# A change to a kernel

A Trainium2 kernel in raw Bass. Each change is traced through the code before it is run; then its result is given, and at the end why.

## The inputs

From the reference program:

~~~python
kernel_name = 'mk_cond_seq_d1_seqx_r4_e2ad25'
~~~

The reference program's inputs, by name, type and shape:

~~~text
x: float32 [2, 1024, 256]
itok_B_34_63: int32 [2]
fside_Bx16xSxS_0: float32 [2, 16, 1024, 1024]
mask_Bx1xSxS_bk0: bool [2, 1, 1024, 1024]
L0_cond_W_ada: float32 [256, 512]
L0_cond_b_ada: float32 [512]
L0_cond_Wq: float32 [256, 256]
L0_cond_bq: float32 [256]
L0_cond_Wk: float32 [256, 256]
L0_cond_bk: float32 [256]
L0_cond_Wv: float32 [256, 256]
L0_cond_bv: float32 [256]
L0_cond_Wo: float32 [256, 256]
L0_cond_bo: float32 [256]
L0_cond_W1: float32 [256, 1024]
L0_cond_b1: float32 [1024]
L0_cond_W2: float32 [1024, 256]
L0_cond_b2: float32 [256]
L0_cond_g2: float32 [256]
L0_cond_beta2: float32 [256]
~~~

## The kernel

This version passes the check below. Parts that the changes do not touch are left out, as marked.

~~~python
import math
from contextlib import ExitStack
import numpy as np
import concourse.bass as bass
from concourse import mybir
P = 128
B, S, D, H, F = 2, 1024, 256, 16, 1024
HD = D // H
U = B * H
T = S // P
DC = D // P
FC = F // P
HALF = T // 2
GT = 4
GN = GT * P
NG = S // GN
QK = 2 * DC
LOTS = ((0, 0, GT), (0, GT, T), (1, 0, T))
LEAD = 2
VW = 32
QUADS = 4
QW = S // QUADS
PARTS = 3
Q_STACK = ((0, 0, 3), (3, 0, 3), (6, 0, 2))
K_STACK = ((0, 0, 2), (2, 0, 2), (4, 0, 3), (7, 2, 3))
STACK_LOADS = 16 * (len(Q_STACK) + len(K_STACK))
RESIDUES = 4
QK_BANKS = (2, 3, 6)
MASK_LOTS = ((1, 1, 2, 1), (1, 1, 1, 0), (1, 1, 2, 1), (1, 1, 0, 1))
STAGED = 4
EPS = 1e-5
MASKED = -3.0e38
NO_KEY = 1.5e38
PE_MASKED = (6,)
POOL_MASKED = [t for t in range(T) if t not in PE_MASKED]
ACT_TILES = (2, 5)
PT_BANKS = (4, 5, 7)
ACT_SAVES = [(t, half) for t in range(T) for half in range(2 if t in ACT_TILES else 1)]
DVE_SAVES = [(t, 1) for t in range(T) if t not in ACT_TILES]
MAGIC = 1.5 * 2.0**23
# ... lines 41 to 43 left out
PI_BELOW = 3.1415925
# ... lines 45 to 49 left out
ALU = mybir.AluOpType
ACT = mybir.ActivationFunctionType
def layer_kernel(nc, a, out):
    q_parts = nc.dram_tensor("q_parts", (B, PARTS, HD, H, S), BF16, kind="Internal").ap()
    k_parts = nc.dram_tensor("k_parts", (B, PARTS, HD, H, S), BF16, kind="Internal").ap()
    x1_dram = nc.dram_tensor("x1_dram", (B, S, D), F32, kind="Internal").ap()
    ctx = ExitStack()
    with ctx:
        def sb(name, shape, dt=F32):
            return ctx.enter_context(nc.sbuf_tensor(name, shape, dt))
        def sem(name):
            return ctx.enter_context(nc.semaphore(name))
        def as_row(name, n):
            return a[name].rearrange("(o n) -> o n", o=1).broadcast_to([P, n])
        def as_columns(name):
            return a[name].rearrange("(c p) -> p c", p=P)
        def as_chunks(name):
            return a[name].rearrange("(c p) n -> p c n", p=P)
        early = ctx.enter_context(ExitStack())
        def early_sb(name, shape, dt=F32):
            return early.enter_context(nc.sbuf_tensor(name, shape, dt))
        ident, ident_bf = sb("ident", [P, P]), sb("ident_bf", [P, P], BF16)
        v_all = sb("v_all", [P, U, T, HD])
        ctx_all = sb("ctx_all", [P, B, T, D])
        q_st = sb("q_st", [P, 2, S], BF16)
        k_st = sb("k_st", [P, 2, S], BF16)
        v_st = sb("v_st", [P, 2, T, VW])
        raw_ctx = sb("raw_ctx", [P, QW])
        neg_max = sb("neg_max", [P, 2, T])
        inv_sum = sb("inv_sum", [P, QW // P, QUADS])
        cols = sb("cols", [P, 2 * FC + 2 * DC])
        t_i, t_bf = sb("t_i", [P, B], I32), sb("t_bf", [P, B], BF16)
        w_o = early_sb("w_o", [P, DC, D])
        w_1 = early_sb("w_1", [P, DC, F])
        w_2 = early_sb("w_2", [P, FC, D])
        neg_mask = early_sb("neg_mask", [P, B, T, S], BF16)
        ring = early_sb("ring", [P, T, S])
        big = early_sb("big", [P, 2, T, S])
        b_o_row = early_sb("b_o_row", [P, D])
        odd_parts = early_sb("odd_parts", [P, QK, PARTS, GN], BF16)
        banks = ctx.enter_context(nc.psum_tensor("banks", [P, 8, 512], F32))
        big_words = big[:, :, :, :].rearrange("p a t s -> p (a t s)")
        taken = [0]
        def carve(*shape, dt=F32):
            n = int(np.prod(shape)) // {U8: 4, BF16: 2}.get(dt, 1)
            flat = big_words[:, taken[0]:taken[0] + n]
            taken[0] += n
            assert taken[0] <= 2 * T * S
            if dt != F32:
                flat = flat.bitcast(dt)
            if len(shape) == 1:
                return flat
            names = "abc"[:len(shape)]
            sizes = dict(zip(names[1:], shape[1:]))
            return flat.rearrange(f"p ({' '.join(names)}) -> p {' '.join(names)}", **sizes)
        def over(row, n):
            return row.rearrange("p (o k) -> p o k", o=1).broadcast_to([P, n, row.shape[-1]])
        x1 = ctx_all
        mask_u8 = [carve(T, S, dt=U8) for _ in range(B)]
        w_q, w_k, w_v = (carve(DC, D) for _ in range(3))
        w_ada = carve(DC, 2 * D)
        w_q_by_dim, w_k_by_dim = (w_ada[:, c, :].rearrange("p (k n) -> p k n", k=DC) for c in range(DC))
        mod = carve(B, 2 * D)
        silu_wide = carve(DC * B, P)
        assert taken[0] == T * S
        qk_parts = [carve(QK, PARTS, GN, dt=BF16), odd_parts]
        xT = [carve(DC, GN) for _ in range(NG)]
        residue = [carve(GN) for _ in range(RESIDUES)]
        idle_tile = odd_parts[:, 0, 0, :]
        b_v = carve(D)
        b_ada = carve(2 * D)
        small = carve(32)
        freqs, b_q, b_k, b_qs = small[:, 0:1], small[:, 1:3], small[:, 3:5], small[:, 5:7]
        t_f, t_q, t_hi, t_lo = small[:, 8:10], small[:, 10:12], small[:, 12:14], small[:, 14:16]
        angle, turns, silu, e_neg = small[:, 16:20], small[:, 20:24], small[:, 24:28], small[:, 28:32]
        stats = carve(B, T, 6)
        mean_var = carve(B, T, 2)
        rstd = carve(B, T)
        consts_in, w_in, ffn_w_in = sem("consts_in"), sem("w_in"), sem("ffn_w_in")
        x_in_ready = [sem(f"x_in_ready{b}") for b in range(B)]
        x1_b_o_ready, x1_saved = sem("x1_b_o_ready"), sem("x1_saved")
        early_in, w_ada_in, b_ada_in = sem("early_in"), sem("w_ada_in"), sem("b_ada_in")
        idle_set = sem("idle_set")
        mask_in, mask_done = [sem(f"mask_in{b}") for b in range(B)], sem("mask_done")
        angle_ready, sin_ready, en_ready = sem("angle_ready"), sem("sin_ready"), sem("en_ready")
        silu_ready, ada_ready = sem("silu_ready"), sem("ada_ready")
        var_ready, std_ready, x1_ready = sem("var_ready"), sem("std_ready"), sem("x1_ready")
        xT_ready, xT_saved = sem("xT_ready"), sem("xT_saved")
        qk_ready, by_dim_ready = sem("qk_ready"), sem("by_dim_ready")
        part1_ready, residue_ready, part2_ready = sem("part1_ready"), sem("residue_ready"), sem("part2_ready")
        part3_ready = [sem(f"part3_ready_{engine}") for engine in ("dve", "pool")]
        parts_saved = [[sem(f"parts_saved{s}_{n}") for n in range(QK)] for s in range(2)]
        v_ready, v_saved, b_qs_ready = sem("v_ready"), sem("v_saved"), sem("b_qs_ready")
        dve_step, pool_step, fixed_ready = sem("dve_step"), sem("pool_step"), sem("fixed_ready")
        bias_in = [sem(f"bias_in{t}") for t in range(T)]
        shifted = sem("shifted")
# ... lines 146 to 150 left out
        def load_bias(sp, u, t):
            sp.dma_start(ring[:, t, :], a["bias"][u, t * P:(t + 1) * P, :]).then_inc(bias_in[t], 16)
        def load_stacks(sp, u, parity):
            for src, dst, stack in ((q_parts, q_st, Q_STACK), (k_parts, k_st, K_STACK)):
                for slot, first, end in stack:
                    rows = slice(slot * HD, (slot + end - first) * HD)
                    sp.dma_start(dst[rows, parity, :],
                                 src[bass.ds(u // H, 1), first:end, :, bass.ds(u % H, 1), :]
                                 .rearrange("b a d h s -> (b a d) (h s)"))\
                      .then_inc(stacks_in[parity], 16)
        def stored_parts(groups):
            return 16 * groups
        def by_dim_columns(name):
            return a[name].rearrange("(h c d) -> d h c", c=DC, d=HD // DC)
        def wait_third(engine, m):
            by_pool = m // QK == B * NG - 1
            engine.wait_ge(part3_ready[by_pool], (m % QK if by_pool else m) + 1)
        def b_qk(n):
            return (b_qs, b_k)[n // DC][:, n % DC:n % DC + 1]
        early_loads = [(t_i[:, :], as_row("itok", B)), (freqs, a["freqs"].rearrange("(p o) -> p o", o=1))]
        const_loads = [
            (ident[:, :], a["ident"]), (b_q, by_dim_columns("bq")),
            (b_k, by_dim_columns("bk")), (b_v, as_row("bv", D)), (b_o_row[:, :], as_row("bo", D)),
        ]
        b_1, b_1s = cols[:, 0:FC], cols[:, FC:2 * FC]
        g_2, beta_2 = cols[:, 2 * FC:2 * FC + DC], cols[:, 2 * FC + DC:]
        ffn_loads = [
            (w_o[:, :, :], as_chunks("Wo")), (w_1[:, :, :], as_chunks("W1")), (w_2[:, :, :], as_chunks("W2")),
            (b_1, as_columns("b1")),
            (g_2, as_columns("g2")), (beta_2, as_columns("beta2")),
        ]
        def project_v(pe, k):
            for i in range(2):
                pe.wait_ge(v_saved, 2 * k + i + 1)
                for j in range(2):
                    t = 2 * i + j
                    for kc in range(DC):
                        last = nc.tensor.matmul(banks[:, 4 + i, j * D:(j + 1) * D],
                                                xT[k % 2][:, kc, t * P:(t + 1) * P], w_v[:, kc, :],
                                                start=(kc == 0), stop=(kc == DC - 1))
                last.then_inc(v_ready, 1)
        def save_v(dve, k):
            b, g = divmod(k, NG)
            for i in range(2):
                dve.wait_ge(v_ready, 2 * k + i + 1)
                kt = g * GT + 2 * i
                nc.vector.tensor_tensor(
                    v_all[:, b * H:(b + 1) * H, kt:kt + 2, :].rearrange("p h t d -> p t h d"),
                    banks[:, 4 + i, :].rearrange("p (t h d) -> p t h d", t=2, h=H),
                    over(b_v, 2).rearrange("p t (h d) -> p t h d", h=H),
                    ALU.add).then_inc(v_saved, 1)
        def wait_apart(engine, *waits):
            targets = [(semaphore, engine.to_reg(value)) for semaphore, value in waits]
            engine.wait_ge(consts_in, 16 * len(const_loads))
            for semaphore, register in targets:
                engine.wait_ge(semaphore, register)
        def scores(pe, u, parity, t, b):
# ... lines 208 to 211 left out
            if t in PE_MASKED:
                for c in range(S // 512):
                    nc.tensor.matmul(banks[:, s + c, :], ident_bf[:, :],
                                     neg_mask[:, b, t, c * 512:(c + 1) * 512], start=True, stop=False)
            for c in range(S // 512):
                last = nc.tensor.matmul(banks[:, s + c, :], q_st[:, parity, t * P:(t + 1) * P],
                                        k_st[:, parity, c * 512:(c + 1) * 512],
                                        start=t not in PE_MASKED, stop=True)
            last.then_inc(scores_ready, 1)
        def shift(dve, u, parity, t):
            s = 2 * (t % 2)
            if t in PE_MASKED:
                in_ring = (bias_in[t], 16 * u + 16)
            else:
                in_ring = (masked, len(POOL_MASKED) * u + POOL_MASKED.index(t) + 1)
            wait_apart(dve, (scores_ready, T * u + t + 1), in_ring)
            nc.vector.tensor_tensor_reduce(
                out=ring[:, t, :], in0=banks[:, s:s + 2, :].rearrange("p b n -> p (b n)"),
                in1=ring[:, t, :], scale=-1.0, scalar=NO_KEY, op0=ALU.add, op1=ALU.min,
                accum_out=neg_max[:, parity, t:t + 1]).then_inc(shifted, 1)
        def exponentials(act, u, parity, t):
            act.wait_ge(shifted, LEAD + T * u + t + 1)
            act.activation(ring[:, t, :], ring[:, t, :], ACT.Exp, scale=-1.0,
                           bias=neg_max[:, parity, t:t + 1]).then_inc(probs_ready, 1)
        block = ctx.enter_context(nc.Block())
        @block.sync
        def _(sp):
            for dst, src in early_loads:
                sp.dma_start(dst, src, allow_slow_non_contiguous=True).then_inc(early_in, 16)
            def load_x(b):
                sp.dma_start(x1[:, b, :, :], a["x"][b, :, :].rearrange("(t p) d -> p t d", p=P))\
                  .then_inc(x_in_ready[b], 16)
            def load_mask(b):
                sp.dma_start(mask_u8[b], a["mask"][b, :, :].rearrange("(t p) k -> p t k", p=P))\
                  .then_inc(mask_in[b], 16)
            load_x(0)
            sp.dma_start(w_ada, as_chunks("W_ada")).then_inc(w_ada_in, 16)
            sp.dma_start(b_ada, as_row("b_ada", 2 * D), allow_slow_non_contiguous=True).then_inc(b_ada_in, 16)
            for w, name in ((w_q, "Wq"), (w_k, "Wk"), (w_v, "Wv")):
                sp.dma_start(w, as_chunks(name)).then_inc(w_in, 16)
            for dst, src in const_loads:
                sp.dma_start(dst, src, allow_slow_non_contiguous=True).then_inc(consts_in, 16)
            load_x(1)
            load_mask(0)
            load_mask(1)
            def store_x1(k):
                b, g = divmod(k, NG)
                sp.wait_ge(x1_b_o_ready, k + 1)
                sp.dma_start(x1_dram[b, g * GN:(g + 1) * GN, :].rearrange("(c p) d -> p c d", p=P),
                             x1[:, b, g * GT:(g + 1) * GT, :]).then_inc(x1_saved, 16)
            for k in range(B * NG):
                b, g = divmod(k, NG)
                if k == NG:
                    for s in range(2):
                        for n in range(QK):
                            sp.wait_ge(parts_saved[s][n], stored_parts(NG // 2))
                    load_stacks(sp, 0, 0)
                if k == NG + 1:
                    load_stacks(sp, 1, 1)
                    store_x1(k)
                for n in range(QK):
                    if k == B * NG - 1:
                        sp.wait_ge(pt_ready[1], T + n + 1)
                        load_bias(sp, 1, n)
                    wait_third(sp, QK * k + n)
                    dst = (q_parts, k_parts)[n // DC]
                    dims = slice(n % DC * (HD // DC), (n % DC + 1) * (HD // DC))
                    sp.dma_start(dst[b, :, dims, :, g * GN:(g + 1) * GN].rearrange("a d h s -> (d h) a s"),
                                 qk_parts[k % 2][:, n, :, :]).then_inc(parts_saved[k % 2][n], 16)
                    if n == 1 and k < B * NG - 1:
                        store_x1(k)
        @block.gpsimd
        def _(pool):
            pool.memset(idle_tile, 0.0).then_inc(idle_set, 1)
            pool.memset(v_st[:, :, :, :], 0.0).then_inc(pool_step, 1)
            pool.wait_ge(pool_step, 1)
            pool.memset(v_st[:, :, :, HD:HD + 1], 1.0)
            pool.wait_ge(consts_in, 16 * len(const_loads))
            pool.tensor_copy(ident_bf[:, :], ident[:, :]).then_inc(fixed_ready, 1)
            pool.wait_ge(x1_ready, NG)
            for dst, src in ffn_loads:
                pool.dma_start(dst, src, allow_slow_non_contiguous=True).then_inc(ffn_w_in, 16)
        @block.scalar
        def _(act):
            act.wait_ge(angle_ready, 1)
            act.activation(silu, angle, ACT.Sin).then_inc(sin_ready, 1)
            act.wait_ge(sin_ready, 1)
            act.activation(e_neg, silu, ACT.Exp, scale=-1.0).then_inc(en_ready, 1)
            def deviation(lot):
                b, first, end = LOTS[lot]
                act.wait_ge(var_ready, lot + 1)
                act.activation(rstd[:, b, first:end], mean_var[:, b, first:end, 1], ACT.Sqrt)\
                   .then_inc(std_ready, 1)
            deviation(0)
            act.wait_ge(w_in, 16 * 3)
            act.wait_ge(ada_ready, B)
            act.activation(w_q_by_dim.rearrange("p k (d h) -> p k d h", h=H),
                           w_q.rearrange("p k (h d) -> p k d h", h=H), ACT.Copy, scale=HD ** -0.5)\
              .then_inc(by_dim_ready, 1)
            act.activation(w_k_by_dim.rearrange("p k (d h) -> p k d h", h=H),
                           w_k.rearrange("p k (h d) -> p k d h", h=H), ACT.Copy).then_inc(by_dim_ready, 1)
            def copy_xT(k):
                act.wait_ge(xT_ready, k + 1)
                for c in range(DC):
                    act.activation(xT[k % 2][:, c, :], banks[:, c, :], ACT.Copy).then_inc(xT_saved, 1)
            def convert_masks(k, lot):
                first = sum(map(sum, MASK_LOTS[:k])) + sum(MASK_LOTS[k][:lot])
                for i in range(first, first + MASK_LOTS[k][lot]):
                    if i % T == 0:
                        act.wait_ge(mask_in[i // T], 16)
                    act.activation(neg_mask[:, i // T, i % T, :], mask_u8[i // T][:, i % T, :], ACT.Copy,
                                   scale=MASKED).then_inc(mask_done, 1)
            def second_part(k, n):
                m = QK * k + n
                act.wait_ge(residue_ready, len(QK_BANKS) + m + 1)
                act.activation(qk_parts[k % 2][:, n, 1, :], residue[m % RESIDUES], ACT.Copy)\
                   .then_inc(part2_ready, 1)
            assert sum(map(sum, MASK_LOTS)) == T * B
            deviation(1)
            copy_xT(0)
            act.wait_ge(b_qs_ready, 1)
            for k in range(B * NG):
                b, g = divmod(k, NG)
                for n in range(QK):
                    act.wait_ge(qk_ready, QK * k + n + 1)
                    if k >= 2:
                        act.wait_ge(parts_saved[k % 2][n], stored_parts(k // 2))
                    act.activation(qk_parts[k % 2][:, n, 0, :], banks[:, QK_BANKS[(QK * k + n) % len(QK_BANKS)], :], ACT.Identity,
                                   bias=b_qk(n)).then_inc(part1_ready, 1)
                    if n > 0:
                        second_part(k, n - 1)
                    if k == B * NG - 1 and n == 2:
                        exponentials(act, 0, 0, 0)
                    if 0 < n < QK - 1:
                        convert_masks(k, n - 1)
                if k + 1 < B * NG:
                    copy_xT(k + 1)
                convert_masks(k, 2)
                second_part(k, QK - 1)
                if k == 0:
                    deviation(2)
# ... lines 353 to 359 left out
        def _(dve):
            steps = [0]
            def step(instruction):
                instruction.then_inc(dve_step, 1)
                steps[0] += 1
                dve.wait_ge(dve_step, steps[0])
# ... lines 366 to 368 left out
            dve.wait_ge(early_in, 16 * len(early_loads))
            step(nc.vector.tensor_copy(t_f, t_i[:, :]))
            step(nc.vector.tensor_scalar(t_q, t_f, 0.01, None, ALU.mult))
            step(nc.vector.tensor_copy(t_bf[:, :], t_q))
            step(nc.vector.tensor_tensor(t_lo, t_q, t_bf[:, :], ALU.subtract))
            step(nc.vector.scalar_tensor_tensor(t_hi, t_bf[:, :], -100.0, t_f, ALU.mult, ALU.add))
            step(nc.vector.scalar_tensor_tensor(t_hi, t_lo, -100.0, t_hi, ALU.mult, ALU.add))
            step(nc.vector.scalar_tensor_tensor(t_q, t_hi, 0.01, t_q, ALU.mult, ALU.add))
            for c in range(DC):
                step(nc.vector.tensor_scalar(angle[:, c * B:(c + 1) * B], t_q, 4000.0, freqs,
                                             ALU.mult, ALU.mult))
            step(nc.vector.tensor_scalar(turns, angle, 1 / (2 * math.pi), None, ALU.mult))
            step(nc.vector.tensor_scalar(turns[:, B:], turns[:, B:], 0.25, None, ALU.add))
            step(nc.vector.tensor_scalar(turns, turns, MAGIC, None, ALU.add))
            step(nc.vector.tensor_scalar(turns, turns, -MAGIC, None, ALU.add))
            for part in (TWO_PI_1, TWO_PI_2, TWO_PI_3):
                step(nc.vector.scalar_tensor_tensor(angle, turns, -part, angle, ALU.mult, ALU.add))
            step(nc.vector.tensor_scalar(angle[:, B:], angle[:, B:], math.pi / 2, None, ALU.add))
            nc.vector.tensor_scalar(angle, angle, PI_BELOW, -PI_BELOW, ALU.min, ALU.max)\
              .then_inc(angle_ready, 1)
            def moments(b, tiles):
                dve.wait_ge(x_in_ready[b], 16)
                for t in tiles:
                    last = nc.vector.bn_stats(stats[:, b, t, :], x1[:, b, t, :])
                return last
            def variance(lot):
                b, first, end = LOTS[lot]
                for t in range(first, end):
                    last = nc.vector.bn_aggr(mean_var[:, b, t, :], stats[:, b, t, :])
                step(last)
                nc.vector.tensor_scalar(mean_var[:, b, first:end, 1], mean_var[:, b, first:end, 1], EPS, None,
                                        ALU.add).then_inc(var_ready, 1)
            step(moments(0, range(GT)))
            dve.wait_ge(en_ready, 1)
            step(nc.vector.tensor_scalar(e_neg, e_neg, 1.0, None, ALU.add))
            step(nc.vector.reciprocal(e_neg, e_neg))
            step(nc.vector.tensor_tensor(silu, silu, e_neg, ALU.mult))
            nc.vector.tensor_copy(silu_wide, silu.rearrange("p (c o) -> p c o", o=1)
                                  .broadcast_to([P, DC * B, P])).then_inc(silu_ready, 1)
            variance(0)
            step(moments(0, range(GT, T)))
            def modulation(b):
                dve.wait_ge(ada_ready, b + 1)
                dve.wait_ge(b_ada_in, 16)
                step(nc.vector.tensor_tensor(mod[:, b, :], banks[:, 6 + b, :], b_ada, ALU.add))
                step(nc.vector.tensor_scalar(mod[:, b, 0:D], mod[:, b, 0:D], 1.0, None, ALU.add))
            def invert_deviation(lot):
                b, first, end = LOTS[lot]
                dve.wait_ge(std_ready, lot + 1)
                step(nc.vector.reciprocal(rstd[:, b, first:end], rstd[:, b, first:end]))
            def scale_x1(k):
                b, g = divmod(k, NG)
                for t in range(g * GT, (g + 1) * GT):
                    last = nc.vector.scalar_tensor_tensor(
                        x1[:, b, t, :], x1[:, b, t, :], mean_var[:, b, t, 0:1], mod[:, b, 0:D],
                        ALU.subtract, ALU.mult)
                step(last)
            def shift_x1(k):
                b, g = divmod(k, NG)
                for t in range(g * GT, (g + 1) * GT):
                    last = nc.vector.scalar_tensor_tensor(
                        x1[:, b, t, :], x1[:, b, t, :], rstd[:, b, t:t + 1], mod[:, b, D:2 * D],
                        ALU.mult, ALU.add)
                last.then_inc(x1_ready, 1)
            def third_part(k, n):
                m = QK * k + n
                dve.wait_ge(part2_ready, m + 1)
                nc.vector.tensor_tensor(qk_parts[k % 2][:, n, 2, :], residue[m % RESIDUES],
                                        qk_parts[k % 2][:, n, 1, :], ALU.subtract).then_inc(part3_ready[0], 1)
            invert_deviation(0)
            modulation(0)
            scale_x1(0)
            shift_x1(0)
            variance(1)
            dve.wait_ge(consts_in, 16 * len(const_loads))
            nc.vector.tensor_scalar(b_qs, b_q, HD ** -0.5, None, ALU.mult).then_inc(b_qs_ready, 1)
            for k in range(B * NG):
                b, g = divmod(k, NG)
                if k == 0:
                    invert_deviation(1)
                    scale_x1(1)
                    shift_x1(1)
                elif k < B * NG - 1:
                    scale_x1(k + 1)
                for n in range(QK):
                    m = QK * k + n
                    dve.wait_ge(part1_ready, m + 1)
                    if m >= RESIDUES:
                        wait_third(dve, m - RESIDUES)
                    nc.vector.scalar_tensor_tensor(residue[m % RESIDUES], banks[:, QK_BANKS[m % len(QK_BANKS)], :], b_qk(n),
                                                   qk_parts[k % 2][:, n, 0, :], ALU.add, ALU.subtract)\
                      .then_inc(residue_ready, 1)
                    if k < B * NG - 1 and n > 0:
                        third_part(k, n - 1)
                    if k == 0 and n < 2:
                        step(moments(1, range(n * GT, n * GT + GT)))
                    if k == 0 and n == 2:
                        variance(2)
# ... lines 467 to 471 left out
                if k < B * NG - 1:
                    third_part(k, QK - 1)
                if k == 0:
                    modulation(1)
                    invert_deviation(2)
        @block.tensor
        def _(pe):
            pe.sem_inc(xT_saved, DC)
            def idle_matmuls(count):
                for _ in range(count):
                    nc.tensor.matmul(banks[:, 5, :], idle_tile[:, 0:P], idle_tile, start=True, stop=True)
            pe.wait_ge(idle_set, 1)
            pe.wait_ge(early_in, 16 * len(early_loads))
            idle_matmuls(18)
            pe.wait_ge(silu_ready, 1)
            pe.wait_ge(w_ada_in, 16)
            for i in range(B):
                for c in range(DC):
                    last = nc.tensor.matmul(banks[:, 6 + i, :], silu_wide[:, c * B + i, :], w_ada[:, c, :],
                                            start=(c == 0), stop=(c == DC - 1))
                last.then_inc(ada_ready, 1)
            idle_matmuls(8)
            pe.wait_ge(consts_in, 16 * len(const_loads))
            def transpose_x1(k):
                b, g = divmod(k, NG)
                pe.wait_ge(x1_ready, k + 1)
                pe.wait_ge(xT_saved, DC * k + DC)
                for c in range(DC):
                    for i in range(GT):
                        last = nc.tensor.transpose(banks[:, c, i * P:(i + 1) * P],
                                                   x1[:, b, g * GT + i, c * P:(c + 1) * P], ident[:, :])
                last.then_inc(xT_ready, 1)
            transpose_x1(0)
            idle_matmuls(4)
            pe.wait_ge(w_in, 16 * 3)
            for k in range(B * NG):
                for n in range(QK):
                    w, c = (w_q_by_dim, w_k_by_dim)[n // DC], n % DC
                    if k == 0 and n % DC == 0:
                        pe.wait_ge(by_dim_ready, n // DC + 1)
                    pe.wait_ge(residue_ready, QK * k + n + 1)
                    for kc in range(DC):
                        if n == 0:
                            pe.wait_ge(xT_saved, DC + DC * k + kc + 1)
                        last = nc.tensor.matmul(banks[:, QK_BANKS[(QK * k + n) % len(QK_BANKS)], :], w[:, kc, c * P:(c + 1) * P],
                                                xT[k % 2][:, kc, :], start=(kc == 0), stop=(kc == DC - 1))
                    last.then_inc(qk_ready, 1)
                    if k == B * NG - 1 and n == 1:
# ... lines 520 to 532 left out
        def pt_bank(half, t):
            return PT_BANKS[(2 * t + half) % 3]
        def wait_half_saved(pe, u, t, half):
            saves, saved = (ACT_SAVES, act_saved) if (t, half) in ACT_SAVES else (DVE_SAVES, dve_saved)
            pe.wait_ge(saved, len(saves) * (u + 1) + saves.index((t, half)) + 1)
        def wait_bank_free(pe, u, t, half):
            if 2 * t + half >= 3:
                wait_half_saved(pe, u, *divmod(2 * t + half - 3, 2))
            else:
                last = max(g for g in range(2 * T) if g % 3 == 2 * t + half)
                wait_half_saved(pe, u - 1, *divmod(last, 2))
        def save_raw(act, u):
            act.wait_ge(pv_done, u + 3)
            act.wait_ge(back_ready, u + 1)
            act.activation(raw_ctx[:, :], banks[:, 6, 0:QW], ACT.Copy).then_inc(raw_saved, 1)
        def back(pe, u):
            pe.wait_ge(raw_saved, u + 2)
            pe.wait_ge(ctx_stored, u + 1)
            for i in range(QW // P):
                last = nc.tensor.transpose(banks[:, 6, i * P:(i + 1) * P],
                                           raw_ctx[:, i * P:(i + 1) * P], ident[:, :])
            last.then_inc(back_ready, 1)
        def invert_sums(dve, u):
            dve.wait_ge(back_ready, u + 2)
            nc.vector.reciprocal(inv_sum[:, :, :], out_back[:, :, :, HD]).then_inc(inv_ready, 1)
        def normalise(dve, u):
            dve.wait_ge(inv_ready, u + 1)
            dst = ctx_all[:, bass.ds(u // H, 1), :, bass.ds((u % H) * HD, HD)]\
                .rearrange("p o (j i) d -> p (o i) j d", i=QW // P)
            nc.vector.tensor_tensor(
                dst, out_back[:, :, :, 0:HD],
                inv_sum[:, :, :].rearrange("p i (j o) -> p i j o", o=1)
                .broadcast_to([P, QW // P, QUADS, HD]),
                ALU.mult).then_inc(ctx_stored, 1)
        def transpose_ctx(pe, k):
            b, g = divmod(k, NG)
            for c in range(DC):
                for i in range(GT):
                    last = nc.tensor.transpose(banks[:, DC * g + c, i * P:(i + 1) * P],
                                               ctx_all[:, b, g * GT + i, c * P:(c + 1) * P], ident[:, :])
            last.then_inc(ctxT_ready, 1)
        def head_pairs(engine, first, end, emit):
            assert first % 2 == 0 and end % 2 == 0
            with engine.Fori(0, (end - first) // 2) as i:
                for parity in range(2):
                    emit(2 * i + first + parity, parity)
        @block.sync
        def _(sp):
            def head(u, parity, ahead=True, first=0):
                for t in range(first, T):
                    sp.wait_ge(pt_ready[1], T + T * u - T + t + 1)
                    load_bias(sp, u, t)
                    if t == 5 and ahead:
                        sp.wait_ge(scores_ready, T * u)
                        load_stacks(sp, u + 1, 1 - parity)
            head(1, 1, first=QK)
            for s in range(2):
                for n in range(QK):
                    sp.wait_ge(parts_saved[s][n], stored_parts(NG * B // 2))
            head_pairs(sp, 2, U - 2, head)
            head(U - 2, 0)
            head(U - 1, 1, ahead=False)
        @block.gpsimd
        def _(pool):
            def mask(u, t):
                pool.wait_ge(bias_in[t], 16 * u + 16)
                pool.tensor_tensor(
                    ring[:, t, :], ring[:, t, :],
                    neg_mask[:, bass.ds(u // H, 1), t, :].rearrange("p o k -> p (o k)"),
                    ALU.add).then_inc(masked, 1)
            def head(u, parity):
                for t in POOL_MASKED:
                    mask(u, t)
            for i in range(B * NG):
                b, g = divmod(i, NG)
                pool.wait_ge(xT_ready, i + 1)
                rows = x1[:, b, g * GT:(g + 1) * GT, :]
                pool.tensor_tensor(rows, rows, over(b_o_row[:, :], GT), ALU.add).then_inc(x1_b_o_ready, 1)
            k = B * NG - 1
            for i, t in enumerate(POOL_MASKED):
                pool.wait_ge(mask_done, t + 1)
                mask(0, t)
                n = i - (len(POOL_MASKED) - 1 - QK)
                if 0 <= n < QK:
                    pool.wait_ge(part2_ready, QK * k + n + 1)
                    pool.tensor_tensor(qk_parts[k % 2][:, n, 2, :], residue[(QK * k + n) % RESIDUES],
                                       qk_parts[k % 2][:, n, 1, :], ALU.subtract).then_inc(part3_ready[1], 1)
            head(1, 1)
            head_pairs(pool, 2, H, head)
            pool.wait_ge(mask_done, T * B)
            head_pairs(pool, H, U, head)
        @block.vector
        def _(dve):
            def head(u, parity, normalises=True, ahead=True):
                for t in range(T):
                    if t == 0:
                        dve.wait_ge(pv_done, u + 1)
                    if t + LEAD < T:
                        shift(dve, u, parity, t + LEAD)
                    elif ahead:
                        shift(dve, u + 1, 1 - parity, t + LEAD - T)
                    if t == 0 and normalises:
                        invert_sums(dve, u - 2)
                    if t not in ACT_TILES:
                        dve.wait_ge(pt_ready[1], T + T * u + t + 1)
                        nc.vector.tensor_copy(pts[parity][:, HALF:T, t * P:(t + 1) * P],
                                              banks[:, pt_bank(1, t), :].rearrange("p (k q) -> p k q", k=HALF))\
                          .then_inc(dve_saved, 1)
                    if t == 0 and normalises:
                        normalise(dve, u - 2)
# ... lines 643 to 646 left out
            head(1, 1, normalises=False)
            dve.wait_ge(x1_saved, 16 * NG * B)
            head_pairs(dve, 2, U - 2, head)
            head(U - 2, 0)
# ... lines 651 to 654 left out
        def _(act):
            def head(u, parity, saves=True, ahead=True):
                for t in range(T):
                    if t + 1 < T:
                        exponentials(act, u, parity, t + 1)
                    elif ahead:
                        exponentials(act, u + 1, 1 - parity, 0)
                    if t == 0:
                        act.wait_ge(pv_done, u + 1)
                        if saves:
                            save_raw(act, u - 2)
                    if t == 4:
                        act.activation(
                            v_st[:, parity, :, 0:HD],
                            v_all[:, bass.ds(u, 1), :, :].rearrange("p o t d -> p (o t) d"),
                            ACT.Copy).then_inc(v_staged, 1)
                    for half in range(2 if t in ACT_TILES else 1):
                        act.wait_ge(pt_ready[half], T * half + T * u + t + 1)
                        act.activation(pts[parity][:, half * HALF:(half + 1) * HALF, t * P:(t + 1) * P],
                                       banks[:, pt_bank(half, t), :].rearrange("p (k q) -> p k q", k=HALF),
                                       ACT.Copy).then_inc(act_saved, 1)
# ... lines 676 to 684 left out
        def _(pe):
            def transposes(u, t):
                pe.wait_ge(probs_ready, T * u + t + 1)
                for half in range(2):
                    wait_bank_free(pe, u, t, half)
                    for k in range(HALF):
                        kt = half * HALF + k
                        last = nc.tensor.transpose(banks[:, pt_bank(half, t), k * P:(k + 1) * P],
                                                   ring[:, t, kt * P:(kt + 1) * P], ident[:, :])
                    last.then_inc(pt_ready[half], 1)
            def values(u, parity, kt):
# ... lines 696 to 705 left out
                if kt == T - 1:
                    last.then_inc(pv_done, 1)
            def head(u, parity, b, ahead=True, before=2):
                for t in range(T):
                    if t + LEAD < T:
                        scores(pe, u, parity, t + LEAD, b)
                    elif ahead:
                        scores(pe, u + 1, 1 - parity, t + LEAD - T, b)
                    transposes(u, t)
                    if t == 0 and before >= 2:
                        back(pe, u - 2)
                    if before >= 1 and t % 2:
                        values(u - 1, 1 - parity, t - 1)
                        values(u - 1, 1 - parity, t)
            pe.sem_inc(pt_ready[1], T)
            pe.sem_inc(pv_done, 2)
            pe.sem_inc(back_ready, 1)
            pe.wait_ge(residue_ready, len(QK_BANKS) + QK * NG * B)
            scores(pe, 0, 0, 1, 0)
            pe.wait_ge(v_saved, 2 + 2 * NG * B)
# ... lines 726 to 777 left out
        GROUPS = B * NG
        UP_BANKS = 4
        EXACT = ((0, 0), (0, 1), (1, 0))
        def proj_bank(k, i):
            return (4, 5, 7, 6, 7, 6, 4, 5)[2 * k + i]
        def xn_bank(k, c):
            return (4, 4, 0, 2)[k] + c
        def of_batch(tensor, b, first, n):
            return tensor[:, bass.ds(b, 1), first:first + n, :].rearrange("p o t d -> p (o t) d")
        @block.sync
        def _(sp):
            sp.wait_ge(x1_saved, 16 * NG * B)
            for b in range(B):
                sp.wait_ge(v_staged, H * (b + 1))
# ... lines 792 to 794 left out
            sp.wait_ge(masked, len(POOL_MASKED) * U)
            sp.dma_start(b_2, as_row("b2", D)).then_inc(rows_in, 16)
            with sp.Fori(0, B) as b:
                for g in range(NG):
# ... lines 799 to 805 left out
        def _(pool):
            def add_b_2(k):
                x2_g = x2[:, k // NG, (k % NG) * GT:(k % NG + 1) * GT, :]
                pool.wait_ge(xn_ready, k + 1)
                pool.tensor_tensor(x2_g, x2_g, over(b_2, GT), ALU.add).then_inc(x2_biased, 1)
            def split_gated(b):
                for g in range(NG):
                    for f in range(FC):
                        pool.wait_ge(gated_hi_ready, FC * NG * b + FC * g + f + 1)
                        pool.tensor_tensor(gated_lo[g][:, f, :], unsplit[:, f % STAGED, :],
                                           gated_hi[g][:, f, :].bitcast(F32), ALU.subtract)\
                            .then_inc(gated_split, 1)
# ... lines 818 to 836 left out
            def copy_ctxT(k):
                act.wait_ge(ctxT_ready, k + 1)
                for c in range(DC):
                    i = DC * (k % NG) + c
                    act.activation(ctxT_hi[:, i, :], banks[:, i, :], ACT.Copy).then_inc(ctxT_hi_ready, 1)
            def deviation_x2(k):
                act.wait_ge(var3_ready, k + 1)
                act.activation(rstd3[:, GT * k:GT * (k + 1)], mean_var3[:, GT * k:GT * (k + 1), 1],
                               ACT.Sqrt).then_inc(std3_ready, 1)
            def normalise_x2(k):
                b = k // NG
                act.wait_ge(shift3_ready, k + 1)
                for t in range(GT * k, GT * (k + 1)):
                    last = act.activation(xn[:, b, t - b * T, :], x2[:, b, t - b * T, :], ACT.Identity,
                                          scale=rstd3[:, t:t + 1], bias=shift3[:, t:t + 1])
                last.then_inc(xn_ready, 1)
            def copy_hT(k):
                act.wait_ge(hT_ready, k + 1)
                for c in range(DC):
                    i = DC * (k % NG) + c
                    if k > 0:
                        act.wait_ge(hT_split, DC * (k - 1) + c + 1)
                    for dst in (unsplit[:, 2 + c, :], hT_hi[k // NG][:, i, :]):
                        last = act.activation(dst, banks[:, xn_bank(k, c), :], ACT.Identity,
                                              scale=g_2[:, c:c + 1], bias=beta_2[:, c:c + 1])
                    last.then_inc(hT_saved, 1)
            def split_weight(hi, w):
                act.activation(hi[:, :, :], w[:, :, :], ACT.Copy).then_inc(w_hi_ready, 1)
            def sigmoid(b, n):
                done = FC * NG * b + n
                act.wait_ge(up_ready, done + 1)
                act.wait_ge(gated_ready, UP_BANKS + done - 2 + 1)
                act.activation(sig[:, n % 2, :], banks[:, n % UP_BANKS, :], ACT.Sigmoid, scale=1.702,
                               bias=b_1s[:, n % FC:n % FC + 1]).then_inc(sig_ready, 1)
            def high_part(b, n):
                g, f = divmod(n, FC)
                act.wait_ge(gated_ready, UP_BANKS + FC * NG * b + n + 1)
                act.activation(gated_hi[g][:, f, :], unsplit[:, f % STAGED, :], ACT.Copy)\
                   .then_inc(gated_hi_ready, 1)
            def activate(b, first=0):
                for n in range(first, NG * FC + 1):
                    if n < NG * FC:
                        sigmoid(b, n)
                    if n > 0:
                        high_part(b, n - 1)
# ... lines 882 to 912 left out
        def _(dve):
            steps = [0]
            def step(instruction):
                instruction.then_inc(dve_step3, 1)
                steps[0] += 1
                dve.wait_ge(dve_step3, steps[0])
            def split_ctxT(k):
                for c in range(DC):
                    i = DC * (k % NG) + c
                    dve.wait_ge(ctxT_hi_ready, DC * k + c + 1)
                    nc.vector.tensor_tensor(ctxT_lo[:, i, :], banks[:, i, :], ctxT_hi[:, i, :].bitcast(F32),
                                            ALU.subtract).then_inc(ctxT_lo_ready, 1)
            def add_proj(k, i):
                b, g = divmod(k, NG)
# ... lines 927 to 929 left out
                nc.vector.tensor_tensor(
                    pair, banks[:, proj_bank(k, i), :].rearrange("p (c d) -> p c d", c=2), pair,
                    ALU.add).then_inc(x2_ready, 1)
                dve.wait_ge(x2_ready, 4 + 2 * k + i + 1)
                for c in range(2):
# ... lines 935 to 937 left out
            def variance_x2(k):
                for t in range(GT * k, GT * (k + 1)):
                    last = nc.vector.bn_aggr(mean_var3[:, t, :], stats3[:, t, :])
                step(last)
                variance = mean_var3[:, GT * k:GT * (k + 1), 1]
                nc.vector.tensor_scalar(variance, variance, EPS, None, ALU.add).then_inc(var3_ready, 1)
            def shift_x2(k):
                dve.wait_ge(std3_ready, k + 1)
                root = rstd3[:, GT * k:GT * (k + 1)]
                step(nc.vector.reciprocal(root, root))
                nc.vector.scalar_tensor_tensor(shift3[:, GT * k:GT * (k + 1)],
                                               mean_var3[:, GT * k:GT * (k + 1), 0], -1.0, root,
                                               ALU.mult, ALU.mult).then_inc(shift3_ready, 1)
            dve.sem_inc(gated_ready, UP_BANKS)
            dve.sem_inc(x2_ready, 4)
# ... lines 953 to 956 left out
            def split_hT(k):
                for c in range(DC):
                    i = DC * (k % NG) + c
                    dve.wait_ge(hT_saved, DC * k + c + 1)
                    nc.vector.tensor_tensor(hT_lo[k // NG][:, i, :], unsplit[:, 2 + c, :],
                                            hT_hi[k // NG][:, i, :].bitcast(F32), ALU.subtract)\
                      .then_inc(hT_split, 1)
            def gate(b, g, late_sums, first=0, end=FC):
                for f in range(first, end):
                    n = FC * NG * b + FC * g + f
                    dve.wait_ge(gated_split, n + 1)
                    dve.wait_ge(sig_ready, 2 + n + 1)
                    nc.vector.scalar_tensor_tensor(unsplit[:, f % STAGED, :], banks[:, f % UP_BANKS, :],
                                                   b_1[:, f:f + 1], sig[:, f % 2, :],
                                                   ALU.add, ALU.mult).then_inc(gated_ready, 1)
                    if f in late_sums:
                        add_proj(NG + g, late_sums.index(f))
            def add_down(b, g):
                dve.wait_ge(x2_biased, NG * b + g + 1)
                for i in range(2):
                    dve.wait_ge(down_ready, 2 * NG * b + 2 * g + i + 1)
                    pair = x2[:, b, g * GT + 2 * i:g * GT + 2 * i + 2, :]
                    nc.vector.tensor_tensor(
                        pair, banks[:, UP_BANKS + i, :].rearrange("p (c d) -> p c d", c=2), pair,
                        ALU.add).then_inc(y_ready, 1)
            nc.vector.tensor_scalar(b_1s, b_1, 1.702, None, ALU.mult).then_inc(b_1s_ready, 1)
            split_ctxT(0)
            split_ctxT(1)
# ... lines 985 to 1032 left out
            def transpose_xn(k):
                b, g = divmod(k, NG)
                pe.wait_ge(xn_ready, k + 1)
                for c in range(DC):
                    for i in range(GT):
                        last = nc.tensor.transpose(banks[:, xn_bank(k, c), i * P:(i + 1) * P],
                                                   xn[:, b, g * GT + i, c * P:(c + 1) * P], ident[:, :])
                last.then_inc(hT_ready, 1)
# ... lines 1041 to 1099 left out
_INS = {
# ... lines 1101 to 1106 left out
def kernel(**inputs):
# ... lines 1108 to 1116 left out
    aps = {n: nc.dram_tensor(f"in_{n}", v.shape, mybir.dt.from_np(v.dtype), kind="ExternalInput").ap()
           for n, v in arrays.items()}
    out = nc.dram_tensor("out_x", (B, S, D), F32, kind="ExternalOutput").ap()
# ... lines 1120 to 1123 left out
~~~

## The check

Each version is built for the chip and then run in the instruction-level simulator with its race detector on. The run must end, and the outputs must be finite and agree with the reference within bounds. A version can fail by a data race, a semaphore race, a deadlock, NaN or inf, wrong values, a read of memory that it has not written, or a refusal by the build. The simulator fills memory that was never written with NaN and refuses most reads of bytes that still belong to an earlier tile.

## Change 1, to the kernel above

~~~diff
--- before.py
+++ after.py
@@ -86,6 +86,7 @@
         ring = early_sb("ring", [P, T, S])
         big = early_sb("big", [P, 2, T, S])
         b_o_row = early_sb("b_o_row", [P, D])
+        w_by_dim = early_sb("w_by_dim", [P, 2, DC, D])
         odd_parts = early_sb("odd_parts", [P, QK, PARTS, GN], BF16)
         banks = ctx.enter_context(nc.psum_tensor("banks", [P, 8, 512], F32))
         big_words = big[:, :, :, :].rearrange("p a t s -> p (a t s)")
@@ -108,7 +109,7 @@
         mask_u8 = [carve(T, S, dt=U8) for _ in range(B)]
         w_q, w_k, w_v = (carve(DC, D) for _ in range(3))
         w_ada = carve(DC, 2 * D)
-        w_q_by_dim, w_k_by_dim = (w_ada[:, c, :].rearrange("p (k n) -> p k n", k=DC) for c in range(DC))
+        w_q_by_dim, w_k_by_dim = (w_by_dim[:, i, :, :] for i in range(2))
         mod = carve(B, 2 * D)
         silu_wide = carve(DC * B, P)
         assert taken[0] == T * S
@@ -116,8 +117,10 @@
         xT = [carve(DC, GN) for _ in range(NG)]
         residue = [carve(GN) for _ in range(RESIDUES)]
         idle_tile = odd_parts[:, 0, 0, :]
+        b_o_wide = residue[RESIDUES - 1][:, 0:DC * P].rearrange("p (c m) -> p c m", c=DC)
         b_v = carve(D)
         b_ada = carve(2 * D)
+        b_o_cols = carve(DC)
         small = carve(32)
         freqs, b_q, b_k, b_qs = small[:, 0:1], small[:, 1:3], small[:, 3:5], small[:, 5:7]
         t_f, t_q, t_hi, t_lo = small[:, 8:10], small[:, 10:12], small[:, 12:14], small[:, 14:16]
@@ -127,9 +130,11 @@
         rstd = carve(B, T)
         consts_in, w_in, ffn_w_in = sem("consts_in"), sem("w_in"), sem("ffn_w_in")
         x_in_ready = [sem(f"x_in_ready{b}") for b in range(B)]
-        x1_b_o_ready, x1_saved = sem("x1_b_o_ready"), sem("x1_saved")
+        x1_saved = sem("x1_saved")
         early_in, w_ada_in, b_ada_in = sem("early_in"), sem("w_ada_in"), sem("b_ada_in")
         idle_set = sem("idle_set")
+        b_o_in, b_ada_ready, b_o_wide_ready = sem("b_o_in"), sem("b_ada_ready"), sem("b_o_wide_ready")
+        b_o_qk_ready, b_o_v_ready = sem("b_o_qk_ready"), sem("b_o_v_ready")
         mask_in, mask_done = [sem(f"mask_in{b}") for b in range(B)], sem("mask_done")
         angle_ready, sin_ready, en_ready = sem("angle_ready"), sem("sin_ready"), sem("en_ready")
         silu_ready, ada_ready = sem("silu_ready"), sem("ada_ready")
@@ -170,7 +175,7 @@
         early_loads = [(t_i[:, :], as_row("itok", B)), (freqs, a["freqs"].rearrange("(p o) -> p o", o=1))]
         const_loads = [
             (ident[:, :], a["ident"]), (b_q, by_dim_columns("bq")),
-            (b_k, by_dim_columns("bk")), (b_v, as_row("bv", D)), (b_o_row[:, :], as_row("bo", D)),
+            (b_k, by_dim_columns("bk")), (b_v, as_row("bv", D)), (b_o_cols, as_columns("bo")),
         ]
         b_1, b_1s = cols[:, 0:FC], cols[:, FC:2 * FC]
         g_2, beta_2 = cols[:, 2 * FC:2 * FC + DC], cols[:, 2 * FC + DC:]
@@ -247,6 +252,7 @@
             load_x(0)
             sp.dma_start(w_ada, as_chunks("W_ada")).then_inc(w_ada_in, 16)
             sp.dma_start(b_ada, as_row("b_ada", 2 * D), allow_slow_non_contiguous=True).then_inc(b_ada_in, 16)
+            sp.dma_start(b_o_row[:, :], as_row("bo", D), allow_slow_non_contiguous=True).then_inc(b_o_in, 16)
             for w, name in ((w_q, "Wq"), (w_k, "Wk"), (w_v, "Wv")):
                 sp.dma_start(w, as_chunks(name)).then_inc(w_in, 16)
             for dst, src in const_loads:
@@ -256,7 +262,7 @@
             load_mask(1)
             def store_x1(k):
                 b, g = divmod(k, NG)
-                sp.wait_ge(x1_b_o_ready, k + 1)
+                sp.wait_ge(x1_ready, k + 1)
                 sp.dma_start(x1_dram[b, g * GN:(g + 1) * GN, :].rearrange("(c p) d -> p c d", p=P),
                              x1[:, b, g * GT:(g + 1) * GT, :]).then_inc(x1_saved, 16)
             for k in range(B * NG):
@@ -286,7 +292,13 @@
             pool.memset(v_st[:, :, :, :], 0.0).then_inc(pool_step, 1)
             pool.wait_ge(pool_step, 1)
             pool.memset(v_st[:, :, :, HD:HD + 1], 1.0)
+            pool.wait_ge(b_ada_in, 16)
+            pool.wait_ge(b_o_in, 16)
+            pool.tensor_tensor(b_ada[:, D:2 * D], b_ada[:, D:2 * D], b_o_row[:, :], ALU.add)\
+                .then_inc(b_ada_ready, 1)
             pool.wait_ge(consts_in, 16 * len(const_loads))
+            pool.tensor_copy(b_o_wide, b_o_cols.rearrange("p (c o) -> p c o", o=1).broadcast_to([P, DC, P]))\
+                .then_inc(b_o_wide_ready, 1)
             pool.tensor_copy(ident_bf[:, :], ident[:, :]).then_inc(fixed_ready, 1)
             pool.wait_ge(x1_ready, NG)
             for dst, src in ffn_loads:
@@ -304,7 +316,6 @@
                    .then_inc(std_ready, 1)
             deviation(0)
             act.wait_ge(w_in, 16 * 3)
-            act.wait_ge(ada_ready, B)
             act.activation(w_q_by_dim.rearrange("p k (d h) -> p k d h", h=H),
                            w_q.rearrange("p k (h d) -> p k d h", h=H), ACT.Copy, scale=HD ** -0.5)\
               .then_inc(by_dim_ready, 1)
@@ -409,7 +420,7 @@
             step(moments(0, range(GT, T)))
             def modulation(b):
                 dve.wait_ge(ada_ready, b + 1)
-                dve.wait_ge(b_ada_in, 16)
+                dve.wait_ge(b_ada_ready, 1)
                 step(nc.vector.tensor_tensor(mod[:, b, :], banks[:, 6 + b, :], b_ada, ALU.add))
                 step(nc.vector.tensor_scalar(mod[:, b, 0:D], mod[:, b, 0:D], 1.0, None, ALU.add))
             def invert_deviation(lot):
@@ -441,13 +452,18 @@
             shift_x1(0)
             variance(1)
             dve.wait_ge(consts_in, 16 * len(const_loads))
-            nc.vector.tensor_scalar(b_qs, b_q, HD ** -0.5, None, ALU.mult).then_inc(b_qs_ready, 1)
+            dve.wait_ge(b_o_qk_ready, 1)
+            nc.vector.tensor_tensor(b_k, b_k, banks[:, 4, D + DC:D + 2 * DC], ALU.subtract)
+            nc.vector.scalar_tensor_tensor(b_qs, b_q, HD ** -0.5, banks[:, 4, D:D + DC], ALU.mult, ALU.subtract)\
+              .then_inc(b_qs_ready, 1)
             for k in range(B * NG):
                 b, g = divmod(k, NG)
                 if k == 0:
                     invert_deviation(1)
                     scale_x1(1)
                     shift_x1(1)
+                    dve.wait_ge(b_o_v_ready, 1)
+                    step(nc.vector.tensor_tensor(b_v, b_v, banks[:, 5, 0:D], ALU.subtract))
                 elif k < B * NG - 1:
                     scale_x1(k + 1)
                 for n in range(QK):
@@ -490,8 +506,14 @@
                     last = nc.tensor.matmul(banks[:, 6 + i, :], silu_wide[:, c * B + i, :], w_ada[:, c, :],
                                             start=(c == 0), stop=(c == DC - 1))
                 last.then_inc(ada_ready, 1)
-            idle_matmuls(8)
             pe.wait_ge(consts_in, 16 * len(const_loads))
+            pe.wait_ge(by_dim_ready, 2)
+            for n in range(QK):
+                w, c = (w_q_by_dim, w_k_by_dim)[n // DC], n % DC
+                for kc in range(DC):
+                    last = nc.tensor.matmul(banks[:, 4, D + n:D + n + 1], w[:, kc, c * P:(c + 1) * P],
+                                            b_o_cols[:, kc:kc + 1], start=(kc == 0), stop=(kc == DC - 1))
+            last.then_inc(b_o_qk_ready, 1)
             def transpose_x1(k):
                 b, g = divmod(k, NG)
                 pe.wait_ge(x1_ready, k + 1)
@@ -502,8 +524,12 @@
                                                    x1[:, b, g * GT + i, c * P:(c + 1) * P], ident[:, :])
                 last.then_inc(xT_ready, 1)
             transpose_x1(0)
-            idle_matmuls(4)
             pe.wait_ge(w_in, 16 * 3)
+            pe.wait_ge(b_o_wide_ready, 1)
+            for kc in range(DC):
+                last = nc.tensor.matmul(banks[:, 5, 0:D], b_o_wide[:, kc, :], w_v[:, kc, :],
+                                        start=(kc == 0), stop=(kc == DC - 1))
+            last.then_inc(b_o_v_ready, 1)
             for k in range(B * NG):
                 for n in range(QK):
                     w, c = (w_q_by_dim, w_k_by_dim)[n // DC], n % DC
@@ -603,11 +629,7 @@
             def head(u, parity):
                 for t in POOL_MASKED:
                     mask(u, t)
-            for i in range(B * NG):
-                b, g = divmod(i, NG)
-                pool.wait_ge(xT_ready, i + 1)
-                rows = x1[:, b, g * GT:(g + 1) * GT, :]
-                pool.tensor_tensor(rows, rows, over(b_o_row[:, :], GT), ALU.add).then_inc(x1_b_o_ready, 1)
+            pool.wait_ge(x1_ready, B * NG)
             k = B * NG - 1
             for i, t in enumerate(POOL_MASKED):
                 pool.wait_ge(mask_done, t + 1)
~~~

### Trace

1. Hunks in order.
- `w_by_dim` [P,2,2,256] F32 is added to early SBUF, and `w_q_by_dim`/`w_k_by_dim` move off `w_ada` onto it.
- `b_o_wide` is a view of `residue[3][:, 0:256]`; `b_o_cols` is a 2-word carve.
- `x1_b_o_ready` goes; `b_o_in`, `b_ada_ready`, `b_o_wide_ready`, `b_o_qk_ready`, `b_o_v_ready` come.
- `const_loads` loads `b_o_cols` instead of `b_o_row`, which gets its own DMA on `b_o_in`.
- `store_x1` waits on `x1_ready`.
- Pool adds `b_o_row` into `b_ada[:, D:2D]` and fills `b_o_wide`.
- ACT loses `wait_ge(ada_ready, B)`; `modulation` waits on `b_ada_ready`.
- DVE corrects `b_k`, `b_qs` from bank 4 and `b_v` from bank 5.
- PE drops two idle groups and adds matmuls into banks 4 and 5.
- Pool's four x1 additions become `wait_ge(x1_ready, B * NG)`.

2. Space in `big`. First half: masks 4096 words, three weights 1536, `w_ada` 1024, `mod` 1024, `silu_wide` 512 = 8192, so the assert holds. Second half: 3072 + 2048 + 2048 + 256 + 512 + 2 + 32 + 96 + 32 + 16 = 8114, at most 8192. The carve fits.

3. Space in SBUF, bytes per partition. Identities 768, `v_all` 16384, `ctx_all` 16384, `q_st` and `k_st` 8192, `v_st` 2048, `raw_ctx` 1024, small tensors 188: 44988. Early: 2048 + 8192 + 8192 + 32768 + 32768 + 65536 + 1024 + 12288 = 162816. Together 207804; with 4096 more, 211900. The usable space is about 208 KiB, about 212,800 bytes, so about 900 bytes remain, and rounding the few small tensors costs under 100. Lines 146 to 150 are left out; the printed allocations fit.

4. Is the algebra right? `mod[:, b, D:2D]` now contains shift + b_ada + b_o, so `shift_x1` yields x1 + b_o, which is what the removed Pool loop stored. Projection then gives W'(x1 + b_o), needing W'b_o subtracted. For q, `b_q * HD**-0.5 - banks[:, 4, D:D+DC]` uses the already scaled `w_q_by_dim`. For k, columns D+2..D+3 come from n = 2, 3. Output row m of column n is by-dim column c*128+m, the same order as `b_qk(n)`. For v, `b_o_wide[:, kc, m]` = b_o[kc*128+p] for every m, so every row of bank 5 is b_o·Wv in ordinary column order, matching `b_v`. `as_columns` gives b_o[c*128+p], matching the chunks of `as_chunks`. Values agree up to fp32 rounding.

5. Who writes `b_ada` and `b_o_row` before the Pool addition? Two DMAs; Pool waits for 16 on each own semaphore. DVE reads `b_ada` only after `b_ada_ready` 1, which that addition raises. The `b_ada_in` wait removed from DVE is therefore carried by Pool.

6. `w_by_dim` is written by ACT after `w_in` 48. The dropped `ada_ready` wait protected `w_ada`, whose bytes are no longer overwritten. PE waits `by_dim_ready` 2 before its first read; the later waits for 1 and 2 in the k = 0 loop are already met.

7. Bank 4. PE writes columns 256..259 in four complete groups. Each `start=True` clears written-bits over the bank, not data, as the Trainium skill's PSUM page states, and no earlier group accumulates again. DVE reads after `b_o_qk_ready` 1. Could `project_v(0)` overwrite D:2D, or collide on the bank, before DVE reads? Its call is left out. In the printed loop, PE at k=0, n=3 waits `residue_ready` 4; with the initial three, consistent with `len(QK_BANKS)`, that needs DVE's residue 0, which comes after both bias corrections and the `b_v` step. A projection issued after the n loop is thus ordered. Between these points the printed PE writes go to banks 0, 1, 5, 2, 3, 6.

8. Bank 5. `idle_matmuls(18)` precedes the new matmuls on PE, whose matmuls complete in order. DVE reads after `b_o_v_ready`. The same n=3 wait stands before a later projection into bank 5.

9. `b_o_wide` shares bytes with `residue[3]`. Pool writes it after `consts_in` 80, PE waits `b_o_wide_ready`, DVE waits `b_o_v_ready` before the n loop, and `residue[3]` is first written at m=3. Pool to PE to DVE is a closed chain. `residue[2]` and below do not overlap it.

10. Legality. The `b_k` subtraction and the `b_qs` form each have one PSUM input, fp32. Pool touches only SBUF. The matmuls are fp32, K=128, M=128, with N=1 or N=256, within one bank. `b_o_cols[:, kc:kc+1]` is 4-byte aligned.

11. Is `b_k` visible in time? It carries no increment, but `b_qs` follows it in the strict FIFO Vector queue. ACT waits `b_qs_ready` before the loop and first uses `b_k` at n=2. DVE uses it after several `step` waits on later instructions. The vector page warns of stale same-engine reads only between neighbours with no semaphore or operation between. `b_k` and `b_qs` do not depend on each other, and `b_v` is closed by its `step`.

12. Deadlock walk. Pool: DMA waits, `b_ada_ready`, `b_o_wide_ready`; nothing from PE. ACT: `deviation(0)` needs DVE `variance(0)`, then `by_dim_ready` 2 needs `w_in`. PE: ada, then `by_dim_ready`, then `b_o_qk_ready`. DVE: `modulation(0)`, x1 group 0, `variance(1)`, then waits `b_o_qk_ready`, already reachable. PE transposes group 0 and gives `b_o_v_ready`; DVE meanwhile needs only ACT's `deviation(1)`, issued before `copy_xT(0)`. No cycle appears.

13. Removed Pool loop. Its waits `xT_ready` 1..4 let Pool overwrite x1 after the transpose; there is no overwrite now. Pool's `mask(0, t)` still waits `mask_done` and `bias_in`; its third parts wait `part2_ready`, which is behind ACT's `parts_saved` wait. `store_x1(k)` waits `x1_ready` k+1, raised after the last instruction of `shift_x1(k)`. At k=3 SP needs 4; the shift for k+1 on DVE lies partly in left-out lines but supplied `transpose_x1(3)` before. DMA and PE both only read x1. `ctx_all` is overwritten after DVE's `x1_saved` 64. `x1_ready` has DVE as its only printed source.

14. Forecast. No fault was found in the printed lines. The riskiest new access is DVE's read of banks 4 and 5 against the V projection; `pe.wait_ge(residue_ready, QK * k + n + 1)` at n=3 closes it. The narrow SBUF margin, about 900 bytes, is the remaining risk. The version is expected to pass.

Verdict before the run: it passes the check (chance of passing: 86 in 100).

### Result

The version passed the check.

## Why change 1 passed

A near version failed with a data race:

~~~text
PsumBankConflict: PSUM bank conflict (core 0): DVE READ(banks) and the earlier PE WRITE(banks) both use PSUM bank 4, partitions 0-31, and nothing orders them: the earlier instruction is PE instruction #40 and engine DVE is only synchronized with PE instructions through #30.
Prior Instruction I-590 :  PE Matmult out=[dt.float32@banks_set+2048:[[4096, 128], [1, 256]]] in=[dt.float32@big_set+5376:[[16384, 128], [1, 256]], dt.float32@big_set+14976:[[16384, 128], [1, 128]]] start_tensor_calc=False stop_tensor_calc=True tile_size=(128, 128) tile_position=(0, 0)  update:S[b_o_v_ready]++1
[cut]
~~~

From that version to this one:

~~~diff
--- before.py
+++ after.py
@@ -464,5 +464,5 @@
                     shift_x1(1)
                     dve.wait_ge(b_o_v_ready, 1)
-                    step(nc.vector.tensor_tensor(b_v, b_v, banks[:, 4, 0:D], ALU.subtract))
+                    step(nc.vector.tensor_tensor(b_v, b_v, banks[:, 5, 0:D], ALU.subtract))
                 elif k < B * NG - 1:
                     scale_x1(k + 1)
@@ -528,5 +528,5 @@
             pe.wait_ge(b_o_wide_ready, 1)
             for kc in range(DC):
-                last = nc.tensor.matmul(banks[:, 4, 0:D], b_o_wide[:, kc, :], w_v[:, kc, :],
+                last = nc.tensor.matmul(banks[:, 5, 0:D], b_o_wide[:, kc, :], w_v[:, kc, :],
                                         start=(kc == 0), stop=(kc == DC - 1))
             last.then_inc(b_o_v_ready, 1)
~~~

The easiest place to break was the new PE write of b_o·Wv, issued while DVE may still be reading the q and k corrections from bank 4. DVE reads `banks[:, 4, D + DC:D + 2 * DC]` and `banks[:, 4, D:D + DC]` after `dve.wait_ge(b_o_qk_ready, 1)`. PE's next waits before the v matmuls (`x1_ready` 1, `xT_saved`, `w_in`, `b_o_wide_ready`) do not depend on those reads, since `shift_x1(0)` raises `x1_ready` before them. The line that keeps this right is `nc.tensor.matmul(banks[:, 5, 0:D], ...)`: a different bank.

The near version wrote `banks[:, 4, 0:D]`. Its columns are disjoint from D to D+3, yet the message reports a conflict on bank 4. Counting PE matmuls and transposes gives 18 + 4 + 8 = 30 at `b_o_qk_ready`, then 8 transposes and 2 v matmuls = 40. This matches "synchronized ... through #30" and "#40". The DVE read is likely the `b_k` or `b_qs` instruction; the message does not name it.

The rule, from the message and the Trainium skill's PSUM page, is that two engines must be ordered per bank and quadrant, whatever the columns. The DVE read of bank 5 waits for `b_o_v_ready`. The near version on a chip: not run.

The trace in hindsight. The forecast was right. Step 7 decided it, by listing the PE writes between the bank 4 read and the n=3 wait as banks 0, 1, 5, 2, 3, 6. Bank 4 is absent there, and that absence is exactly what the near version lost. The space sums recount to 8192, 8114 and 211900, leaving about 900 bytes. Steps 7 and 8 rest partly on the unseen call of `project_v` and on an initial `residue_ready` of three; step 13 rests partly on unseen shifts. The pass settles these doubts, and the SBUF margin, for the build and the simulator only. Step 11's reliance on queue order for `b_k` is likewise untested on a chip.

To carry over. When a change adds a matmul into a PSUM bank that also holds a small result another engine still has to read, check that a wait orders that read and the write, whichever comes first. Disjoint columns do not help; a separate bank does.
